# Attention blocks: the helper that keeps semaphore waits apart from the next instruction now uses a small VectorE/GpSimd add in place of a register add

A Trainium2 kernel in raw Bass, reviewed for correctness before it was run.

## The reference

~~~python
import numpy as np
import jax
import jax.numpy as jnp
def _softmax(x, axis=-1):
    return jax.nn.softmax(x, axis=axis)
def _gelu(x):
    return jax.nn.gelu(x, approximate=True)
def _silu(x):
    return jax.nn.silu(x)
def _sigmoid(x):
    return jax.nn.sigmoid(x)
def _layernorm(x, axis=-1, eps=1e-05):
    m = jnp.mean(x, axis=axis, keepdims=True)
    v = jnp.var(x, axis=axis, keepdims=True)
    return (x - m) / jnp.sqrt(v + eps)
def _scatter_add(tgt, idx, src, axis=0):
    return tgt.at[idx].add(src)
def _segment_sum(src, seg, n):
    return jax.ops.segment_sum(src, seg, n)
kernel_name = 'mk_decoder_postln_d1_seqx_r4_041e54'
def setup_inputs(seed: int=0):
    np.random.seed(seed)
    _w = jnp.asarray
    def _rec_inputs():
        import jax
        import jax.numpy as jnp
        _rk = jax.random.key(seed)
        x = 7.22e-05 + 1 * jax.random.normal(jax.random.fold_in(_rk, 1), (64, 128, 256), jnp.float32)
        _lenS = 128 - jax.random.randint(jax.random.fold_in(_rk, 7), (64,), 0, max(1, 128 // 4) + 1, jnp.int32)
        _lenS2 = 128 - jax.random.randint(jax.random.fold_in(_rk, 8), (64,), 0, max(1, 128 // 4) + 1, jnp.int32)
        _ctx_1024P = jax.random.normal(jax.random.fold_in(_rk, 11), (64, 16, 256), jnp.float32)
        _ctx_1024c = jax.random.dirichlet(jax.random.fold_in(_rk, 511), 0.3 * jnp.ones((16,), jnp.float32), (64, 128))
        _ctx_1024t = jnp.einsum('bsk,bkd->bsd', _ctx_1024c, _ctx_1024P)
        _ctx_1024t = _ctx_1024t * jax.lax.rsqrt(jnp.mean(jnp.square(_ctx_1024t)) + 1e-12) * 0.953939
        ctx_1024 = 4.13588e-05 + 0.999923 * (_ctx_1024t + 0.3 * jax.random.normal(jax.random.fold_in(_rk, 611), (64, 128, 256), jnp.float32))
        return (x, ctx_1024)
    x, ctx_1024 = _rec_inputs()
    def _L0_attn_setup():
        import jax, jax.numpy as jnp
        import numpy as np
        NUM_HEADS = 16
        N_EMBD = 256
        def alibi_bias(num_heads: int, seq_len: int) -> jnp.ndarray:
            pos = jnp.arange(seq_len, dtype=jnp.float32)
            dgrid = pos[None, :] - pos[:, None]
            slopes = 2.0 ** (-8.0 / num_heads * (jnp.arange(num_heads, dtype=jnp.float32) + 1.0))
            bias = slopes[:, None, None] * dgrid[None, :, :]
            return jnp.where(dgrid[None, :, :] > 0, -jnp.inf, bias)
        key = jax.random.key(seed)
        k1, k2, k3 = jax.random.split(key, 3)
        B, L, E = (2, 512, N_EMBD)
        x = jax.random.normal(k1, (B, L, E), dtype=jnp.float32)
        w_in = jax.random.normal(k2, (3 * E, E), dtype=jnp.float32) * 0.02
        w_out = jax.random.normal(k3, (E, E), dtype=jnp.float32) * 0.02
        return {'x': x, 'w_in': w_in, 'w_out': w_out}
    _L0_attn_all = _L0_attn_setup()
    _L0_attn_in = {k: v for k, v in _L0_attn_all.items() if k in ('w_in', 'w_out')}
    del _L0_attn_all
    def _L0_xattn_setup():
        import jax, jax.numpy as jnp
        import numpy as np
        B, S, D, H = (4, 512, 256, 16)
        DK = D // H
        def _split_heads(x):
            b, s, _ = x.shape
            return x.reshape(b, s, H, DK).transpose(0, 2, 1, 3)
        key = jax.random.key(seed)
        ks = jax.random.split(key, 8)
        scale = 1.0 / np.sqrt(D)
        return {'q': jax.random.normal(ks[0], (B, S, D), jnp.float32), 'k': jax.random.normal(ks[1], (B, S, D), jnp.float32), 'v': jax.random.normal(ks[2], (B, S, D), jnp.float32), 'Wq': jax.random.normal(ks[3], (D, D), jnp.float32) * scale, 'bq': jnp.zeros((D,), jnp.float32), 'Wk': jax.random.normal(ks[4], (D, D), jnp.float32) * scale, 'bk': jnp.zeros((D,), jnp.float32), 'Wv': jax.random.normal(ks[5], (D, D), jnp.float32) * scale, 'bv': jnp.zeros((D,), jnp.float32), 'Wo': jax.random.normal(ks[6], (D, D), jnp.float32) * scale, 'bo': jnp.zeros((D,), jnp.float32)}
    _L0_xattn_all = _L0_xattn_setup()
    _L0_xattn_in = {k: v for k, v in _L0_xattn_all.items() if k in ('Wq', 'bq', 'Wk', 'bk', 'Wv', 'bv', 'Wo', 'bo')}
    del _L0_xattn_all
    def _L0_ffn_setup():
        import jax, jax.numpy as jnp
        import numpy as np
        import math
        E = 8
        K = 2
        CF = 1.2
        D = 256
        H = 1024
        key = jax.random.key(seed)
        k0, k1, k2, k3 = jax.random.split(key, 4)
        B, T = (8, 512)
        x_btd = jax.random.normal(k0, (B, T, D), jnp.float32)
        Wr = jax.random.normal(k1, (D, E), jnp.float32) / np.sqrt(D)
        br = jnp.zeros((E,), jnp.float32)
        W1 = jax.random.normal(k2, (E, D, H), jnp.float32) / np.sqrt(D)
        b1 = jnp.zeros((E, H), jnp.float32)
        W2 = jax.random.normal(k3, (E, H, D), jnp.float32) / np.sqrt(H)
        b2 = jnp.zeros((E, D), jnp.float32)
        return dict(x_btd=x_btd, Wr=Wr, br=br, W1=W1, b1=b1, W2=W2, b2=b2)
    _L0_ffn_all = _L0_ffn_setup()
    _L0_ffn_in = {k: v for k, v in _L0_ffn_all.items() if k in ('Wr', 'br', 'W1', 'b1', 'W2', 'b2')}
    del _L0_ffn_all
    return {'x': x, 'ctx_1024': ctx_1024, 'L0_attn_w_in': _L0_attn_in['w_in'], 'L0_attn_w_out': _L0_attn_in['w_out'], 'L0_xattn_Wq': _L0_xattn_in['Wq'], 'L0_xattn_bq': _L0_xattn_in['bq'], 'L0_xattn_Wk': _L0_xattn_in['Wk'], 'L0_xattn_bk': _L0_xattn_in['bk'], 'L0_xattn_Wv': _L0_xattn_in['Wv'], 'L0_xattn_bv': _L0_xattn_in['bv'], 'L0_xattn_Wo': _L0_xattn_in['Wo'], 'L0_xattn_bo': _L0_xattn_in['bo'], 'L0_ffn_Wr': _L0_ffn_in['Wr'], 'L0_ffn_br': _L0_ffn_in['br'], 'L0_ffn_W1': _L0_ffn_in['W1'], 'L0_ffn_b1': _L0_ffn_in['b1'], 'L0_ffn_W2': _L0_ffn_in['W2'], 'L0_ffn_b2': _L0_ffn_in['b2']}
def reference(x, ctx_1024, L0_attn_w_in, L0_attn_w_out, L0_xattn_Wq, L0_xattn_bq, L0_xattn_Wk, L0_xattn_bk, L0_xattn_Wv, L0_xattn_bv, L0_xattn_Wo, L0_xattn_bo, L0_ffn_Wr, L0_ffn_br, L0_ffn_W1, L0_ffn_b1, L0_ffn_W2, L0_ffn_b2):
    import jax
    import jax.numpy as jnp
    def _L0_attn_ref(x, w_in, w_out):
        import jax, jax.numpy as jnp
        import numpy as np
        NUM_HEADS = 16
        N_EMBD = 256
        def alibi_bias(num_heads: int, seq_len: int) -> jnp.ndarray:
            pos = jnp.arange(seq_len, dtype=jnp.float32)
            dgrid = pos[None, :] - pos[:, None]
            slopes = 2.0 ** (-8.0 / num_heads * (jnp.arange(num_heads, dtype=jnp.float32) + 1.0))
            bias = slopes[:, None, None] * dgrid[None, :, :]
            return jnp.where(dgrid[None, :, :] > 0, -jnp.inf, bias)
        B, L, E = x.shape
        H = NUM_HEADS
        D = E // H
        qkv = jnp.einsum('ble,fe->blf', x, w_in)
        q, k, v = jnp.split(qkv, 3, axis=-1)
        def to_heads(t):
            return t.reshape(B, L, H, D).transpose(0, 2, 1, 3)
        q, k, v = (to_heads(q), to_heads(k), to_heads(v))
        scale = 1.0 / jnp.sqrt(jnp.asarray(D, dtype=x.dtype))
        scores = jnp.einsum('bhqd,bhkd->bhqk', q, k) * scale
        scores = scores + alibi_bias(H, L)[None]
        attn = jax.nn.softmax(scores, axis=-1)
        ctx = jnp.einsum('bhqk,bhkd->bhqd', attn, v)
        ctx = ctx.transpose(0, 2, 1, 3).reshape(B, L, E)
        return jnp.einsum('ble,fe->blf', ctx, w_out)
    def _L0_xattn_ref(q, k, v, Wq, bq, Wk, bk, Wv, bv, Wo, bo):
        import jax, jax.numpy as jnp
        import numpy as np
        B, S, D, H = (4, 512, 256, 16)
        DK = D // H
        def _split_heads(x):
            b, s, _ = x.shape
            return x.reshape(b, s, H, DK).transpose(0, 2, 1, 3)
        Q = _split_heads(q @ Wq + bq)
        K = _split_heads(k @ Wk + bk)
        V = _split_heads(v @ Wv + bv)
        scores = jnp.einsum('bhqd,bhkd->bhqk', Q, K)
        weights = jax.nn.softmax(scores, axis=-1)
        x = jnp.einsum('bhqk,bhkd->bhqd', weights, V)
        x = x.transpose(0, 2, 1, 3).reshape(q.shape[0], -1, D)
        return x @ Wo + bo
    def _L0_ffn_ref(x_btd, Wr, br, W1, b1, W2, b2):
        import jax, jax.numpy as jnp
        import numpy as np
        import math
        E = 8
        K = 2
        CF = 1.2
        D = 256
        H = 1024
        B, T, Dm = x_btd.shape
        N = B * T
        x = x_btd.reshape(N, Dm)
        cap = int(math.ceil(CF * N / E))
        probs = jax.nn.softmax(x @ Wr + br, axis=-1)
        gates, ids = jax.lax.top_k(probs, K)
        flat_ids = ids.reshape(-1)
        flat_g = gates.reshape(-1)
        M = N * K
        order = jnp.lexsort((-flat_g, flat_ids))
        s_ids = flat_ids[order]
        s_tok = (order // K).astype(jnp.int32)
        s_g = flat_g[order]
        counts = jnp.bincount(flat_ids, length=E)
        starts = jnp.concatenate([jnp.zeros((1,), counts.dtype), jnp.cumsum(counts)[:-1]])
        rank = jnp.arange(M) - starts[s_ids]
        valid = rank < cap
        pos = jnp.where(valid, s_ids * cap + rank, E * cap)
        disp_tok = jnp.zeros((E * cap + 1,), jnp.int32).at[pos].set(s_tok)[:E * cap]
        disp_g = jnp.zeros((E * cap + 1,), x.dtype).at[pos].set(s_g)[:E * cap]
        xg = x[disp_tok].reshape(E, cap, Dm)
        h = jax.nn.silu(jnp.einsum('ecd,edh->ech', xg, W1) + b1[:, None, :])
        out = jnp.einsum('ech,ehd->ecd', h, W2) + b2[:, None, :]
        gated = out * disp_g.reshape(E, cap, 1)
        y = jnp.zeros((N, Dm), x.dtype).at[disp_tok].add(gated.reshape(E * cap, Dm))
        return y.reshape(B, T, Dm)
    x = _layernorm(x + _L0_attn_ref(x, L0_attn_w_in, L0_attn_w_out), axis=-1)
    x = _layernorm(x + _L0_xattn_ref(x, ctx_1024, ctx_1024, L0_xattn_Wq, L0_xattn_bq, L0_xattn_Wk, L0_xattn_bk, L0_xattn_Wv, L0_xattn_bv, L0_xattn_Wo, L0_xattn_bo), axis=-1)
    x = _layernorm(x + _L0_ffn_ref(x, L0_ffn_Wr, L0_ffn_br, L0_ffn_W1, L0_ffn_b1, L0_ffn_W2, L0_ffn_b2), axis=-1)
    return x
_drawn_inputs = setup_inputs
def setup_inputs(seed=0):
    import zlib
    import numpy as np
    out = dict(_drawn_inputs(seed))
    spreads = {'L0_xattn_bq': (0.0, 0.1),
     'L0_xattn_bk': (0.0, 0.8),
     'L0_xattn_bv': (0.0, 0.1),
     'L0_xattn_bo': (0.0, 0.1),
     'L0_ffn_br': (0.0, 0.1),
     'L0_ffn_b1': (0.0, 0.317),
     'L0_ffn_b2': (0.0, 0.1)}
    factors = {}
    for name, (base, spread) in spreads.items():
        noise = np.random.default_rng([zlib.crc32(name.encode()), seed]).standard_normal(out[name].shape)
        drawn = base * np.exp(spread * noise) if base else spread * noise
        out[name] = jnp.asarray(drawn.astype(out[name].dtype))
    for name, factor in factors.items():
        out[name] = (out[name] * factor).astype(out[name].dtype)
    return out
~~~

## The kernel before

This version passed the check below.

Parts that the change does not touch are left out, as marked.

~~~python
import concourse.bass as bass
from concourse import mybir
from contextlib import ExitStack
FP32 = mybir.dt.float32
BF16 = mybir.dt.bfloat16
ALU = mybir.AluOpType
ACT = mybir.ActivationFunctionType
AX = mybir.AxisListType.X
P = 128
D = 256
H = 16
DK = D // H
NB = 4
G = NB * P
HALVES = D // P
HEADS_HALF = H // HALVES
QUADS = H // 4
VW = 32
RING = 4
EPS = 1e-5
def wait(eng, sem, value):
    if not isinstance(value, int) or value > 0:
        eng.wait_ge(sem, value)
def wait_apart(eng, scratch, *waits):
    for sem, value in waits:
        eng.wait_ge(sem, value)
    eng.reg_add(scratch, scratch, 1)
def attention_block(nc, causal, groups, x_in, ctx_in, x_out, w, consts):
    kv_own = ctx_in is not None
    n_tr = HALVES * (2 if kv_own else 1)
    n_proj = n_tr + 2 * HALVES
    n_b = n_proj + QUADS + HALVES
    n_c = 1 + QUADS + 4
    tag = "self_" if causal else "cross_"
    with ExitStack() as c:
        def sb(name, shape, dt=FP32):
            return c.enter_context(nc.sbuf_tensor(tag + name, shape, dt))
        def sem(name):
            return c.enter_context(nc.semaphore(tag + name))
        x = sb("x", [P, 2, NB, D])
        ctx = sb("ctx", [P, 2, NB, D]) if kv_own else x
        xT = sb("xT", [P, HALVES, G])
        cT = sb("cT", [P, HALVES, G]) if kv_own else xT
        q = sb("q", [P, HALVES, G])
        qm = sb("qm", [P, 2, H, G])
        k = sb("k", [P, 2, HALVES, G])
        v = sb("v", [P, 2, NB, H, VW])
        pr = sb("pr", [P, 2, 4, G])
        oq = sb("oq", [P, 2, G])
        on = sb("on", [P, NB, D])
        oT = sb("oT", [P, HALVES, G])
        y = sb("y", [P, 2, NB, D])
        wq = sb("wq", [P, HALVES, D])
        wk = sb("wk", [P, HALVES, D])
        wv = sb("wv", [P, HALVES, D])
        wo = sb("wo", [P, HALVES, D])
        sel = sb("sel", [P, H, P], BF16)
        mT = sb("mT", [P, G], BF16)
        ident = sb("ident", [P, P])
        ident_b = sb("ident_b", [P, P], BF16)
        head_mask = sb("head_mask", [P, HEADS_HALF])
        mx = sb("mx", [P, NB, H])
        m2 = sb("m2", [P, NB, 2 * H], BF16)
        rden = sb("rden", [P, NB, 4])
        stats = sb("stats", [P, NB, 6])
        mv = sb("mv", [P, NB, 2])
        rstd = sb("rstd", [P, NB])
        minus_half = sb("minus_half", [P, NB])
        if causal:
            bias_tab = sb("bias_tab", [P, H, P], BF16)
        if kv_own:
            bq = sb("bq", [P, HALVES])
            bk = sb("bk", [P, HALVES])
            bv = sb("bv", [P, D])
            bo = sb("bo", [P, D])
        A = [c.enter_context(nc.psum_tensor(f"{tag}A{i}", [P, G], FP32)) for i in range(RING)]
        B = [c.enter_context(nc.psum_tensor(f"{tag}B{i}", [P, G], FP32)) for i in range(2)]
        C = [c.enter_context(nc.psum_tensor(f"{tag}C{i}", [P, G], FP32)) for i in range(2)]
        const_in = sem("const_in")
        sel_in = sem("sel_in")
        table_in = sem("table_in")
        const_ready = sem("const_ready")
        x_loaded = [sem(f"x_loaded{i}") for i in range(2)]
        c_loaded = [sem(f"c_loaded{i}") for i in range(2)]
        y_stored = [sem(f"y_stored{i}") for i in range(2)]
        a_full = sem("a_full")
        b_full = sem("b_full")
        b_done = sem("b_done")
        c_full = sem("c_full")
        c_done = sem("c_done")
        max_done = sem("max_done")
        m2_ready = sem("m2_ready")
        exp_done = sem("exp_done")
        sel_done = sem("sel_done")
        qm_done = sem("qm_done")
        bo_added = sem("bo_added")
        stats_done = sem("stats_done")
        rstd_done = sem("rstd_done")
        y_ready = sem("y_ready")
        dve_chain = sem("dve_chain")
        pool_chain = sem("pool_chain")
        block = c.enter_context(nc.Block())
        def bx(g):
            if isinstance(g, int) and g == 0:
                return 0
            return n_proj + (g - 1) * n_b
        def b_oq(g, quad):
            last = isinstance(g, int) and g == groups - 1
            return n_proj + g * n_b + (0 if last else n_proj) + quad
        def b_ot(g, half):
            return b_oq(g, QUADS) + half
        def c_m(g):
            return 2 + g * n_c
        def c_on(g, quad):
            return c_m(g) + 1 + quad
        def c_v(g, i):
            if isinstance(g, int) and g == 0:
                return i
            return c_m(g - 1) + 1 + QUADS - 1 + i
        def c_on_last(g):
            last = isinstance(g, int) and g == groups - 1
            return c_m(g) + QUADS + (0 if last else 2)
        def c_out(g, i):
            return c_on_last(g) + 1 + i
        def c_quad(g, quad):
            return c_on(g, quad) if quad < QUADS - 1 else c_on_last(g)
        def bank(ring, g_par, index_of):
            return ring[index_of % 2]
        def steps(eng, first, body, last_first=False):
            body(0, 0)
            body(1, 1)
            with eng.Fori(1, groups // 2 - 1) as it:
                for par in range(2):
                    body(it * 2 + par, par)
# ... lines 135 to 181 left out
        CONST_N = 16 * (6 + (4 if kv_own else 0))
        @block.tensor
        def _(pe):
# ... lines 185 to 225 left out
            def score_max(g, par):
                for h in range(H):
# ... lines 228 to 231 left out
                    if h < RING:
                        wait(pe, exp_done, g * H - RING + h + 1)
                    else:
                        wait(pe, max_done, g * H + h - RING + 1)
# ... lines 236 to 254 left out
            def scores(g, par, quad):
                for h in range(4 * quad, 4 * quad + 4):
# ... lines 257 to 259 left out
                    if h >= RING:
                        wait(pe, exp_done, g * H + h - RING + 1)
                    b = A[h % RING]
                    nc.tensor.matmul(b[:, :], sel[:, h, :], mT[:, :], start=True, stop=False)
# ... lines 264 to 267 left out
            def weigh(g, par, quad):
                b_begin(b_oq(g, quad))
                wait(pe, sel_done if causal else exp_done, g * H + 4 * quad + 4)
                if quad == 0:
                    wait(pe, c_done, c_v(g, 1) + 1)
# ... lines 273 to 329 left out
        def _(act):
# ... lines 331 to 336 left out
                    for half in range(HALVES):
                        act.wait_ge(b_full, base + n + 1)
                        if not (isinstance(g, int) and g == 0):
                            wait(act, c_full, c_v(g - 1, 1) + 1)
                        nc.scalar.copy(dst[:, half, :], B[(pb + n) % 2][:, :]).then_inc(b_done, 1)
                        n += 1
                for half in range(HALVES):
                    act.wait_ge(b_full, base + n + 1)
                    wait(act, qm_done, g * H)
                    nc.scalar.activation(q[:, half, :], B[(pb + n) % 2][:, :], ACT.Identity,
                                         bias=bq[:, half:half + 1] if kv_own else 0.0,
                                         scale=1.0 if kv_own else DK ** -0.5).then_inc(b_done, 1)
                    n += 1
                for half in range(HALVES):
                    act.wait_ge(b_full, base + n + 1)
                    wait(act, a_full, (g - 1) * 2 * H)
                    nc.scalar.activation(k[:, par, half, :], B[(pb + n) % 2][:, :], ACT.Identity,
                                         bias=bk[:, half:half + 1] if kv_own else 0.0).then_inc(b_done, 1)
                    n += 1
            def exps(g, par, quad):
                if quad >= 2:
                    wait(act, b_full, b_oq(g, quad - 2) + 1)
                elif not (isinstance(g, int) and g == 0):
                    wait(act, b_full, b_oq(g - 1, quad + 2) + 1)
                for j in range(4):
                    h = 4 * quad + j
                    act.wait_ge(a_full, g * 2 * H + H + h + 1)
                    nc.scalar.activation(pr[:, quad % 2, j, :], A[h % RING][:, :], ACT.Exp).then_inc(exp_done, 1)
            def copy_quad(g, par, quad):
                act.wait_ge(b_full, b_oq(g, quad) + 1)
                if quad >= 2:
                    wait(act, c_full, c_quad(g, quad - 2) + 1)
                elif not (isinstance(g, int) and g == 0):
                    wait(act, c_full, c_quad(g - 1, quad + 2) + 1)
                b = B[(par_of(b_oq, g, par, 0) + quad) % 2]
                nc.scalar.copy(oq[:, quad % 2, :], b[:, :]).then_inc(b_done, 1)
            def copy_out(g, par):
                for half in range(HALVES):
                    act.wait_ge(b_full, b_ot(g, half) + 1)
                    if not (isinstance(g, int) and g == 0):
                        wait(act, c_full, c_out(g - 1, 1) + 1)
                    b = B[(par_of(b_ot, g, par, 0) + half) % 2]
                    nc.scalar.copy(oT[:, half, :], b[:, :]).then_inc(b_done, 1)
            copy_in(0, 0)
            def step(g, par):
                if not (isinstance(g, int) and g == groups - 1):
                    copy_in(g + 1, 1 - par)
                exps(g, par, 0)
                for quad in range(1, QUADS):
                    exps(g, par, quad)
                    copy_quad(g, par, quad - 1)
                copy_quad(g, par, QUADS - 1)
                copy_out(g, par)
            steps(act, 0, step)
        @block.vector
        def _(dve):
            chain = {"n": 0, "base": 0}
            scratch = dve.alloc_register(tag + "dve_scratch")
            dve.reg_mov(scratch, 0)
            def link(ins):
                chain["n"] += 1
                ins.then_inc(dve_chain, 1)
                dve.wait_ge(dve_chain, chain["base"] + chain["n"])
            if not causal:
                nc.vector.memset(mT[:, :], 0.0)
            nc.vector.memset(v[:, 0], 0.0)
            link(nc.vector.memset(v[:, 1], 0.0))
            nc.vector.memset(v[:, 0, :, :, DK:DK + 1], 1.0)
            nc.vector.memset(v[:, 1, :, :, DK:DK + 1], 1.0)
            nc.vector.memset(minus_half[:, :], -0.5)
            dve.wait_ge(const_in, CONST_N)
            nc.vector.tensor_copy(ident_b[:], ident[:])
            dve.wait_ge(sel_in, 16)
            if causal:
                dve.wait_ge(table_in, 32)
                nc.vector.tensor_copy(mT[:, :], qm[:, 1, 8, :])
                nc.vector.tensor_copy(bias_tab[:].rearrange("p h k -> p (h k)"),
                                      qm[:, 1, 4:8, :].rearrange("p a b -> p (a b)"))
            nc.vector.tensor_copy(sel[:].rearrange("p h k -> p (h k)"),
                                  qm[:, 1, 0:4, :].rearrange("p a b -> p (a b)")).then_inc(const_ready, 1)
            START = chain["n"]
            def mask_q(g, par):
                for h in range(H):
                    half = h // HEADS_HALF
                    if h % HEADS_HALF == 0:
                        dve.wait_ge(b_done, bx(g) + n_tr + half + 1)
                        if h == 0 and not (isinstance(g, int) and g < 2):
                            dve.wait_ge(a_full, (g - 1) * 2 * H)
                    nc.vector.tensor_scalar(qm[:, par, h, :], q[:, half, :],
                                            head_mask[:, h % HEADS_HALF:h % HEADS_HALF + 1], None,
                                            ALU.mult).then_inc(qm_done, 1)
            def take_v(g, par):
                for i in range(2):
                    dve.wait_ge(c_full, c_v(g, i) + 1)
                    if not (isinstance(g, int) and g < 2):
                        wait(dve, b_full, b_oq(g - 2, QUADS - 1) + 1)
                    b = C[(par_of(c_v, g, par, 0) + i) % 2]
                    out = v[:, par, 2 * i:2 * i + 2, :, 0:DK]
                    src = b[:, :].rearrange("p (n h d) -> p n h d", n=2, h=H)
                    if kv_own:
                        ins = nc.vector.tensor_tensor(
                            out, src, bv[:, :].rearrange("p (h d) -> p h d", h=H).unsqueeze(1).to_broadcast([P, 2, H, DK]), ALU.add)
                    else:
                        ins = nc.vector.tensor_copy(out, src)
                    ins.then_inc(c_done, 1)
            def maxes(g, par):
                for h in range(H):
                    dve.wait_ge(a_full, g * 2 * H + h + 1)
                    nc.vector.tensor_reduce(mx[:, :, h], A[h % RING][:, :].rearrange("p (n k) -> p n k", n=NB), AX,
                                            ALU.max).then_inc(max_done, 1)
                dve.wait_ge(max_done, (g + 1) * H)
                wait(dve, c_full, c_m(g - 1) + 1) if not (isinstance(g, int) and g == 0) else None
                link(nc.vector.tensor_copy(m2[:, :, 0:H], mx[:, :, :]))
                nc.vector.tensor_tensor(m2[:, :, H:2 * H], mx[:, :, :], m2[:, :, 0:H], ALU.subtract).then_inc(m2_ready, 1)
            def take_max(g, par):
                dve.wait_ge(c_full, c_m(g) + 1)
                b = C[par_of(c_m, g, par)]
                nc.vector.tensor_copy(mT[0:2 * H, :], b[0:2 * H, :].bitcast(BF16)[:, 0:G]).then_inc(c_done, 1)
            def normalise_quad(g, par, quad):
                dve.wait_ge(c_full, c_quad(g, quad) + 1)
                b = C[par_of(c_quad, g, par, quad)][:, :].rearrange("p (n j d) -> p n j d", n=NB, j=4)
                wait(dve, c_done, c_quad(g, quad))
                link(nc.vector.reciprocal(rden[:, :, :], b[:, :, :, DK]))
                if quad == 0 and not (isinstance(g, int) and g == 0):
                    dve.wait_ge(b_full, b_ot(g - 1, 1) + 1)
                out = on[:, :, quad * 4 * DK:(quad + 1) * 4 * DK].rearrange("p n (j d) -> p n j d", j=4)
                nc.vector.tensor_tensor(out, b[:, :, :, 0:DK], rden[:, :, :].unsqueeze(3).to_broadcast([P, NB, 4, DK]),
                                        ALU.mult).then_inc(c_done, 1)
            def residual(g, par):
                for i in range(2):
                    dve.wait_ge(c_full, c_out(g, i) + 1)
                    if i == 0:
                        if kv_own:
                            dve.wait_ge(bo_added, g + 1)
                        if not (isinstance(g, int) and g < 2):
                            dve.wait_ge(y_stored[par], (g - par) * 8)
                    b = C[par_of(c_out, g, par, i)]
                    nc.vector.tensor_tensor(y[:, par, 2 * i:2 * i + 2, :].rearrange("p n d -> p (n d)"), b[:, :],
                                            x[:, par, 2 * i:2 * i + 2, :].rearrange("p n d -> p (n d)"),
                                            ALU.add).then_inc(c_done, 1)
            def layernorm_stats(g, par):
                dve.wait_ge(c_done, c_out(g, 1) + 1)
                for n in range(NB):
                    ins = nc.vector.bn_stats(stats[:, n, :], y[:, par, n, :])
                ins.then_inc(dve_chain, 1)
                chain["n"] += 1
                waits = [(dve_chain, chain["base"] + chain["n"])]
                if not (isinstance(g, int) and g == 0):
                    waits.append((rstd_done, g))
                wait_apart(dve, scratch, *waits)
                for n in range(NB):
                    ins = nc.vector.bn_aggr(mv[:, n, :], stats[:, n, :])
                ins.then_inc(stats_done, 1)
            def layernorm_apply(g, par):
                dve.wait_ge(stats_done, g + 1)
                dve.wait_ge(rstd_done, g + 1)
                for n in range(NB):
                    ins = nc.vector.tensor_scalar(y[:, par, n, :], y[:, par, n, :], mv[:, n, 0:1], rstd[:, n:n + 1],
                                                  ALU.subtract, ALU.mult)
                ins.then_inc(y_ready, 1)
            mask_q(0, 0)
            take_v(0, 0)
            def step(g, par):
                first = isinstance(g, int) and g == 0
                last = isinstance(g, int) and g == groups - 1
                links = 1 + QUADS + 1
                chain["base"], chain["n"] = START + g * links - (0 if first else 1), 0
                maxes(g, par)
                if not first:
                    layernorm_stats(g - 1, 1 - par)
                take_max(g, par)
                if not first:
                    layernorm_apply(g - 1, 1 - par)
                if not last:
                    mask_q(g + 1, 1 - par)
                for quad in range(QUADS - 1):
                    normalise_quad(g, par, quad)
                if not last:
                    take_v(g + 1, 1 - par)
                normalise_quad(g, par, QUADS - 1)
                residual(g, par)
                if last:
                    layernorm_stats(g, par)
                    layernorm_apply(g, par)
            steps(dve, 0, step)
        @block.gpsimd
        def _(pool):
            pool.wait_ge(const_in, CONST_N)
            pool.wait_ge(const_ready, 1)
            scratch = pool.alloc_register(tag + "pool_scratch")
            pool.reg_mov(scratch, 0)
            def clear_future(g, par):
                for h in range(H):
                    wait_apart(pool, scratch, (exp_done, g * H + h + 1))
                    t = pr[:, (h // 4) % 2, h % 4, :].rearrange("p (n k) -> p n k", n=NB)
                    nc.gpsimd.affine_select(out=t, in_=t, compare_op=ALU.is_ge, fill=0.0, base=0,
                                            pattern=[[0, NB], [1, P]], channel_multiplier=-1).then_inc(sel_done, 1)
            def add_bo(g, par):
                pool.wait_ge(b_full, bx(g) + HALVES)
                nc.gpsimd.tensor_tensor(x[:, par], x[:, par], bo[:, :].unsqueeze(1).to_broadcast([P, NB, D]),
                                        ALU.add).then_inc(bo_added, 1)
            def inverse_deviation(g, chained):
                waits = [(stats_done, g + 1)]
                if not (isinstance(g, int) and g == 0):
                    waits.append((y_ready, g))
                wait_apart(pool, scratch, *waits)
                nc.gpsimd.tensor_scalar(rstd[:, :], mv[:, :, 1], EPS, None, ALU.add).then_inc(pool_chain, 1)
                pool.wait_ge(pool_chain, g + 1)
                nc.gpsimd.tensor_tensor(rstd[:, :], rstd[:, :], minus_half[:, :], ALU.pow).then_inc(rstd_done, 1)
            def step(g, par):
                last = isinstance(g, int) and g == groups - 1
                if kv_own:
                    add_bo(g, par)
                if not (isinstance(g, int) and g == 0):
                    inverse_deviation(g - 1, 0)
                if causal:
                    clear_future(g, par)
                if last:
                    inverse_deviation(g, 0)
            steps(pool, 0, step)
I32 = mybir.dt.int32
E = 8
HID = 1024
HT = HID // P
BITS = 30
def logits_block(nc, tiles, x2_dram, x2, wr_dram, br_dram, ident_dram, logits):
    groups = tiles // NB
    with ExitStack() as c:
        ident = c.enter_context(nc.sbuf_tensor("lg_ident", [P, P], FP32))
        wr = c.enter_context(nc.sbuf_tensor("lg_wr", [P, HALVES, E], FP32))
        br = c.enter_context(nc.sbuf_tensor("lg_br", [P, E], FP32))
        xT = c.enter_context(nc.sbuf_tensor("lg_xT", [P, 2, HALVES, G], FP32))
        tb = [c.enter_context(nc.psum_tensor(f"lg_T{i}", [P, G], FP32)) for i in range(4)]
        lb = [c.enter_context(nc.psum_tensor(f"lg_L{i}", [P, NB, E], FP32)) for i in range(2)]
        const_in = c.enter_context(nc.semaphore("lg_const_in"))
        x_loaded = [c.enter_context(nc.semaphore(f"lg_x_loaded{i}")) for i in range(4)]
        t_full = c.enter_context(nc.semaphore("lg_t_full"))
        a_copied = c.enter_context(nc.semaphore("lg_a_copied"))
        d_copied = c.enter_context(nc.semaphore("lg_d_copied"))
        l_full = c.enter_context(nc.semaphore("lg_l_full"))
        l_done = c.enter_context(nc.semaphore("lg_l_done"))
        block = c.enter_context(nc.Block())
        @block.sync
        def _(sp):
            sp.dma_start(ident[:], ident_dram).then_inc(const_in, 16)
            sp.dma_start(wr[:], wr_dram.rearrange("(t p) n -> p t n", p=P)).then_inc(const_in, 16)
            sp.dma_start(br[:], br_dram.rearrange("(a n) -> a n", a=1).to_broadcast([P, E])).then_inc(const_in, 16)
            for g in range(groups):
                if g >= 4:
                    sp.wait_ge(x_loaded[g % 4], 16 * (g // 4))
                sp.dma_start(x2[:, g * NB:(g + 1) * NB, :],
                             x2_dram[g * G:(g + 1) * G, :].rearrange("(b p) n -> p b n", p=P)).then_inc(x_loaded[g % 4], 16)
        @block.tensor
        def _(pe):
            pe.wait_ge(const_in, 48)
            def logits_of(g):
                pe.wait_ge(a_copied, g + 1)
                pe.wait_ge(d_copied, g + 1)
                if g >= 2:
                    pe.wait_ge(l_done, g - 1)
                for n in range(NB):
                    for t in range(HALVES):
                        last = nc.tensor.matmul(lb[g % 2][:, n, :], xT[:, g % 2, t, n * P:(n + 1) * P], wr[:, t, :],
# ... lines 600 to 623 left out
        def _(dve):
            def take(g):
                dve.wait_ge(l_full, g + 1)
                nc.vector.tensor_tensor(logits[:, g * NB:(g + 1) * NB, :], lb[g % 2][:, :, :],
                                        br[:, :].unsqueeze(1).to_broadcast([P, NB, E]), ALU.add).then_inc(l_done, 1)
            dve.wait_ge(const_in, 48)
            for g in range(groups):
# ... lines 631 to 637 left out
def route_block(nc, tiles, cap, logits, x2, xg_dram, gates, slots, consts):
    dump = E * cap
    CH = P // E
    F = tiles * P // CH
    TJ = F // P
    with ExitStack() as c:
        def sb(name, shape, dt=FP32):
            return c.enter_context(nc.sbuf_tensor("rt_" + name, shape, dt))
        def sem(name):
            return c.enter_context(nc.semaphore("rt_" + name))
# ... lines 648 to 677 left out
        bt = c.enter_context(nc.psum_tensor("rt_T", [P, G], FP32))
        bc = c.enter_context(nc.psum_tensor("rt_C", [P, 8], FP32))
# ... lines 680 to 711 left out
        def _(dve):
# ... lines 713 to 725 left out
            dve.wait_ge(act_done, 1)
            link(v.tensor_reduce(col2[:], pr[:], AX, ALU.add))
            link(v.reciprocal(col[:], col2[:]))
            link(v.tensor_tensor(pr[:], pr[:], wide(col[:]), ALU.mult))
# ... lines 730 to 732 left out
            for kth, chosen in enumerate((first, second)):
# ... lines 734 to 738 left out
                if kth == 0:
                    link(v.scalar_tensor_tensor(gm[:], chosen[:], -2.0, pr[:], ALU.mult, ALU.add))
                    link(v.tensor_reduce(gates[:, 1, :], gm[:], AX, ALU.max))
            link(v.tensor_tensor(eq[:], first[:], second[:], ALU.add))
            link(v.tensor_tensor(cand[:], pr[:], eq[:], ALU.mult))
            by_run = "p (c j) e -> p j e c"
            for j in range(TJ):
                ins = v.scalar_tensor_tensor(runs[:, j], eq[:].rearrange(by_run, j=TJ)[:, j], -1.0,
                                             cand[:].rearrange(by_run, j=TJ)[:, j], ALU.add, ALU.add)
            ins.then_inc(routed, 1)
            dve.wait_ge(pe_done, 1)
            link(v.tensor_copy(gt[:], bt[:]))
            base = n[0]
            with dve.Fori(0, BITS) as i:
                v.tensor_tensor(tryv[:], thr[:], bit[:], ALU.bitwise_or).then_inc(dve_done, 1)
                dve.wait_ge(dve_done, i * 4 + (base + 1))
                v.tensor_scalar(junk[:], gt[:], tryv[:].bitcast(FP32), 0.0, ALU.is_ge, ALU.add,
                                accum_out=cnt[:]).then_inc(counted, 1)
                dve.wait_ge(total, i + 1)
# ... lines 758 to 766 left out
            link(v.tensor_scalar(equal[:], gt[:], t, None, ALU.is_equal))
            link(v.tensor_tensor_scan(sc_a[:], ones[:], above[:], 0.0, ALU.mult, ALU.add))
            link(v.tensor_tensor_scan(sc_e[:], ones[:], equal[:], 0.0, ALU.mult, ALU.add))
            v.tensor_copy(tot[:, 0:1], sc_a[:, F - 1:F])
            link(v.tensor_copy(tot[:, 1:2], sc_e[:, F - 1:F]))
            v.engine_nop().then_inc(routed, 1) if False else v.memset(junk[:, 0:1], 0.0).then_inc(routed, 1)
            dve.wait_ge(pe_done, 2)
            link(v.tensor_copy(off[:], bc[:, 2:4]))
            link(v.tensor_scalar(need[:], bc[:, 4:5], -1.0, float(cap), ALU.mult, ALU.add))
            link(v.scalar_tensor_tensor(sc_e[:], sc_e[:], off[:, 1:2], equal[:], ALU.add, ALU.subtract))
            link(v.scalar_tensor_tensor(sc_a[:], sc_a[:], off[:, 0:1], above[:], ALU.add, ALU.subtract))
            link(v.scalar_tensor_tensor(equal[:], sc_e[:], need[:, 0:1], equal[:], ALU.is_lt, ALU.mult))
            link(v.scalar_tensor_tensor(sc_a[:], sc_e[:], need[:, 0:1], sc_a[:], ALU.min, ALU.add))
            link(v.tensor_tensor(equal[:], equal[:], above[:], ALU.add))
            v.scalar_tensor_tensor(gt[:], sc_a[:], ebase[:, 0:1], equal[:], ALU.add, ALU.mult).then_inc(routed, 1)
            dve.wait_ge(pe_done, 3)
            for j in range(TJ):
                ins = v.tensor_copy(st[:].rearrange(by_run, j=TJ)[:, j], bt[:].rearrange("p (j e c) -> p j e c", j=TJ, e=E)[:, j])
            link(ins)
            for kth, chosen in enumerate((first, second)):
                link(v.tensor_tensor(cand[:], chosen[:], st[:], ALU.mult))
                link(v.tensor_reduce(col[:], cand[:], AX, ALU.add))
                link(v.tensor_scalar(slots[:, kth, :], col[:], float(dump), None, ALU.add))
            v.memset(junk[:, 0:1], 0.0).then_inc(routed, 1)
        @block.gpsimd
        def _(pool):
            pool.wait_ge(routed, 5)
            for t in range(tiles):
                for kth in range(2):
                    nc.gpsimd.indirect_dma_start(xg_dram, bass.IndirectOffsetOnAxis(ap=slots[:, kth, t:t + 1], axis=0),
                                                 x2[:, t, :], None, bounds_check=dump - 1,
                                                 oob_is_err=False).then_inc(scattered, 16)
            pool.wait_ge(scattered, 32 * tiles)
def experts_block(nc, cap, xg_dram, og_dram, w, ident_dram):
    CHUNK = 4 * P
    chunks = [(s, min(CHUNK, cap - s)) for s in range(0, cap, CHUNK)]
    NC = len(chunks)
    UP = 4
# ... lines 805 to 809 left out
    with ExitStack() as c:
        def sb(name, shape, dt=FP32):
            return c.enter_context(nc.sbuf_tensor("ex_" + name, shape, dt))
        def sem(name):
            return c.enter_context(nc.semaphore("ex_" + name))
# ... lines 815 to 823 left out
        T = [c.enter_context(nc.psum_tensor(f"ex_T{i}", [P, G], FP32)) for i in range(2)]
        U = [c.enter_context(nc.psum_tensor(f"ex_U{i}", [P, G], FP32)) for i in range(UP)]
        Dn = [c.enter_context(nc.psum_tensor(f"ex_D{i}", [P, D], FP32)) for i in range(2)]
# ... lines 827 to 832 left out
        block = c.enter_context(nc.Block())
        def pairwise(eng, body):
            def pair(e0):
                for j in range(2):
                    for ch in range(NC):
                        body(e0 + j, j, ch)
            pair(0)
            with eng.Fori(1, pairs - 1) as it:
                pair(it * 2)
            pair(E - 2)
# ... lines 843 to 965 left out
        def _(dve):
# ... lines 967 to 974 left out
            def take_o(e, j, ch):
# ... lines 976 to 981 left out
                for b, (off, n) in enumerate(tiles_of[ch]):
                    idx = o_before(e, ch) + b
                    dve.wait_ge(d_full, idx + 1)
                    nc.vector.tensor_tensor(o[0:n, pr, b, :], Dn[(j * per_e + before[ch] + b) % 2][0:n, :],
                                            b2[0:n, j, :], ALU.add).then_inc(d_done, 1)
            take_x(0, 0, 0)
            def body(e, j, ch):
# ... lines 989 to 996 left out
def combine_block(nc, tiles, cap, x2, gates, slots, og_dram, out_dram):
    dump = E * cap
    groups = tiles // NB
    R = 3
    with ExitStack() as c:
        def sb(name, shape, dt=FP32):
            return c.enter_context(nc.sbuf_tensor("cb_" + name, shape, dt))
        def sem(name):
            return c.enter_context(nc.semaphore("cb_" + name))
# ... lines 1006 to 1019 left out
        def _(sp):
# ... lines 1021 to 1026 left out
            sp.wait_ge(stored, 16 * groups)
        @block.gpsimd
        def _(pool):
            nc.gpsimd.memset(minus_half[:], -0.5)
            nc.gpsimd.memset(zero[:], 0.0).then_inc(ready, 1)
            pool.wait_ge(zeroed, 16)
            def gather(g):
                if g >= R:
                    pool.wait_ge(summed, g - R + 1)
                for n in range(NB):
                    for kth in range(2):
                        t = g * NB + n
                        nc.gpsimd.indirect_dma_start(r[:, g % R, kth, n, :], None, og_dram,
                                                     bass.IndirectOffsetOnAxis(ap=slots[:, kth, t:t + 1], axis=0),
                                                     bounds_check=dump).then_inc(gathered[g % R], 16)
            def inverse_deviation(g):
                pool.wait_ge(stats_done, g + 1)
                if g >= 2:
                    pool.wait_ge(y_ready, g - 1)
                nc.gpsimd.tensor_scalar(shift[:, g % 2], mv[:, g % 2, :, 0], -1.0, None, ALU.mult)
                nc.gpsimd.tensor_scalar(rstd[:, g % 2], mv[:, g % 2, :, 1], EPS, None, ALU.add).then_inc(pool_chain, 1)
                pool.wait_ge(pool_chain, 2 * g + 1)
                pool.wait_ge(ready, 1)
                nc.gpsimd.tensor_tensor(rstd[:, g % 2], rstd[:, g % 2], minus_half[:], ALU.pow).then_inc(pool_chain, 1)
                pool.wait_ge(pool_chain, 2 * g + 2)
                nc.gpsimd.tensor_tensor(shift[:, g % 2], shift[:, g % 2], rstd[:, g % 2], ALU.mult).then_inc(rstd_done, 1)
            for g in range(groups):
                gather(g)
# ... lines 1055 to 1059 left out
        def _(dve):
# ... lines 1061 to 1065 left out
            for g in range(groups):
                dve.wait_ge(gathered[g % R], 16 * 2 * NB * (g // R + 1))
                for kth in range(2):
                    for n in range(NB):
                        t = g * NB + n
                        ins = nc.vector.scalar_tensor_tensor(x2[:, t, :], r[:, g % R, kth, n, :], gates[:, kth, t:t + 1],
                                                             x2[:, t, :], ALU.mult, ALU.add)
                    if kth == 0:
                        link(ins)
# ... lines 1075 to 1095 left out
def fill_block(nc, dram, rows):
    with ExitStack() as c:
        n = 8
        z = c.enter_context(nc.sbuf_tensor("fill_z", [P, n * D], FP32))
        made = c.enter_context(nc.semaphore("fill_made"))
        filled = c.enter_context(nc.semaphore("fill_filled"))
# ... lines 1102 to 1119 left out
def decoder_layer(nc, ins, out):
# ... lines 1121 to 1124 left out
    x1 = nc.dram_tensor("x1", [tokens, D], FP32, kind="Internal").ap()
    x2d = nc.dram_tensor("x2", [tokens, D], FP32, kind="Internal").ap()
    xg = nc.dram_tensor("xg", [E * cap, D], FP32, kind="Internal").ap()
    og = nc.dram_tensor("og", [E * cap + 1, D], FP32, kind="Internal").ap()
# ... lines 1129 to 1133 left out
    with ExitStack() as c:
        x2 = c.enter_context(nc.sbuf_tensor("x2_sb", [P, tiles, D], FP32))
        logits = c.enter_context(nc.sbuf_tensor("logits", [P, tiles, E], FP32))
        gates = c.enter_context(nc.sbuf_tensor("gates", [P, 2, tiles], FP32))
        slots = c.enter_context(nc.sbuf_tensor("slots", [P, 2, tiles], I32))
# ... lines 1139 to 1142 left out
def tables(tokens):
# ... lines 1144 to 1170 left out
    iota8 = np.tile(np.arange(E, dtype=np.float32) - E, (P, 1))
# ... lines 1172 to 1175 left out
def kernel(**inputs):
# ... lines 1177 to 1194 left out
    for name, v in arrays.items():
        v = _np.ascontiguousarray(v)
        feed["in_" + name] = v
        ins[name] = nc.dram_tensor("in_" + name, v.shape, _mybir.dt.from_np(v.dtype), kind="ExternalInput").ap()
    out = nc.dram_tensor("out", (b * s, d), _mybir.dt.float32, kind="ExternalOutput").ap()
# ... lines 1200 to 1203 left out
~~~

## The change

Some instructions (`bn_aggr`, `affine_select`, the GpSimd `tensor_scalar`) should not carry the semaphore waits themselves, so `wait_apart` places a cheap instruction between the waits and the real work. The change swaps the register add for a one-column `tensor_tensor` on the same engine. It works on the small SBUF tiles `scratch_v` and `scratch_p`, reading column 1 and writing column 0. The tiles are zeroed once by VectorE, and the two register allocations go away.

~~~diff
--- before.py
+++ after.py
@@ -20,12 +20,12 @@
 EPS = 1e-5
 def wait(eng, sem, value):
     if not isinstance(value, int) or value > 0:
         eng.wait_ge(sem, value)
-def wait_apart(eng, scratch, *waits):
+def wait_apart(engine, scratch, *waits):
     for sem, value in waits:
-        eng.wait_ge(sem, value)
-    eng.reg_add(scratch, scratch, 1)
+        engine.wait_ge(sem, value)
+    engine.tensor_tensor(scratch[:, 0:1], scratch[:, 1:2], scratch[:, 1:2], ALU.add)
 def attention_block(nc, causal, groups, x_in, ctx_in, x_out, w, consts):
     kv_own = ctx_in is not None
     n_tr = HALVES * (2 if kv_own else 1)
     n_proj = n_tr + 2 * HALVES
@@ -65,8 +65,10 @@
         stats = sb("stats", [P, NB, 6])
         mv = sb("mv", [P, NB, 2])
         rstd = sb("rstd", [P, NB])
         minus_half = sb("minus_half", [P, NB])
+        scratch_v = sb("scratch_v", [P, 2])
+        scratch_p = sb("scratch_p", [P, 2])
         if causal:
             bias_tab = sb("bias_tab", [P, H, P], BF16)
         if kv_own:
             bq = sb("bq", [P, HALVES])
@@ -390,10 +392,8 @@
             steps(act, 0, step)
         @block.vector
         def _(dve):
             chain = {"n": 0, "base": 0}
-            scratch = dve.alloc_register(tag + "dve_scratch")
-            dve.reg_mov(scratch, 0)
             def link(ins):
                 chain["n"] += 1
                 ins.then_inc(dve_chain, 1)
                 dve.wait_ge(dve_chain, chain["base"] + chain["n"])
@@ -403,8 +403,10 @@
             link(nc.vector.memset(v[:, 1], 0.0))
             nc.vector.memset(v[:, 0, :, :, DK:DK + 1], 1.0)
             nc.vector.memset(v[:, 1, :, :, DK:DK + 1], 1.0)
             nc.vector.memset(minus_half[:, :], -0.5)
+            nc.vector.memset(scratch_v[:, :], 0.0)
+            nc.vector.memset(scratch_p[:, :], 0.0)
             dve.wait_ge(const_in, CONST_N)
             nc.vector.tensor_copy(ident_b[:], ident[:])
             dve.wait_ge(sel_in, 16)
             if causal:
@@ -482,9 +484,9 @@
                 chain["n"] += 1
                 waits = [(dve_chain, chain["base"] + chain["n"])]
                 if not (isinstance(g, int) and g == 0):
                     waits.append((rstd_done, g))
-                wait_apart(dve, scratch, *waits)
+                wait_apart(nc.vector, scratch_v, *waits)
                 for n in range(NB):
                     ins = nc.vector.bn_aggr(mv[:, n, :], stats[:, n, :])
                 ins.then_inc(stats_done, 1)
             def layernorm_apply(g, par):
@@ -522,13 +524,11 @@
         @block.gpsimd
         def _(pool):
             pool.wait_ge(const_in, CONST_N)
             pool.wait_ge(const_ready, 1)
-            scratch = pool.alloc_register(tag + "pool_scratch")
-            pool.reg_mov(scratch, 0)
             def clear_future(g, par):
                 for h in range(H):
-                    wait_apart(pool, scratch, (exp_done, g * H + h + 1))
+                    wait_apart(nc.gpsimd, scratch_p, (exp_done, g * H + h + 1))
                     t = pr[:, (h // 4) % 2, h % 4, :].rearrange("p (n k) -> p n k", n=NB)
                     nc.gpsimd.affine_select(out=t, in_=t, compare_op=ALU.is_ge, fill=0.0, base=0,
                                             pattern=[[0, NB], [1, P]], channel_multiplier=-1).then_inc(sel_done, 1)
             def add_bo(g, par):
@@ -538,9 +538,9 @@
             def inverse_deviation(g, chained):
                 waits = [(stats_done, g + 1)]
                 if not (isinstance(g, int) and g == 0):
                     waits.append((y_ready, g))
-                wait_apart(pool, scratch, *waits)
+                wait_apart(nc.gpsimd, scratch_p, *waits)
                 nc.gpsimd.tensor_scalar(rstd[:, :], mv[:, :, 1], EPS, None, ALU.add).then_inc(pool_chain, 1)
                 pool.wait_ge(pool_chain, g + 1)
                 nc.gpsimd.tensor_tensor(rstd[:, :], rstd[:, :], minus_half[:, :], ALU.pow).then_inc(rstd_done, 1)
             def step(g, par):
~~~

## The check

The check is the build for the chip, then a run in the instruction-level simulator with its race detector on. The run must end, and the outputs must be finite and agree with the reference within bounds. The ways it can end:

A. it passes
B. a data race: two accesses to the same memory (SBUF, PSUM or DRAM) that nothing orders, a PSUM bank conflict among them
C. a semaphore race: a wait that different increments can meet, or an increment or clear that is not ordered with a wait and can change what the wait sees
D. deadlock or hang: instructions wait on each other for ever, whether the build finds the cycle, the simulator stops, or the run times out
E. NaN or inf turns up in an output or on the way
F. wrong values: finite, but they differ from the reference by more than the check allows
G. a read of memory that was never written or still holds another tile's data, or an access out of bounds
H. the build refuses the kernel: no space, an operand or instruction that the hardware rules do not allow, or a check of the builder such as low-precision accumulation
I. the chip stops the program with an error

## The review, before the run

The carrier used to touch only a register. It now reads and writes SBUF, so it becomes a party to every memory hazard.

**Initialisation.** VectorE zeroes both tiles before the `sel` copy that ends in `.then_inc(const_ready, 1)`, and GpSimd starts with `pool.wait_ge(const_ready, 1)`. This is the path `minus_half` already uses. VectorE first uses `scratch_v` in `layernorm_stats(0, ...)` at step 1, after several `link` waits that cover the memset. No read is uninitialised, and the sum is 0 + 0.

**Read against write.** The carrier reads `scratch[:, 1:2]` and writes `scratch[:, 0:1]`. The bytes are disjoint, so it has no RAW or WAR against an earlier carrier.

**Write against write, VectorE.** There is one carrier per group. Between two of them come the links in `maxes` and `normalise_quad`, which wait on `dve_chain` increments of later VectorE instructions. Ordered.

**Write against write, GpSimd, `inverse_deviation`.** After the carrier, `tensor_scalar` increments `pool_chain` and `pool.wait_ge(pool_chain, g + 1)` follows. That wait closes the carrier too. The cross block uses only this path, so it is safe.

**Write against write, GpSimd, `clear_future`.** This place deserves the least trust. In the self block, 16 iterations per group each do `wait_apart(nc.gpsimd, scratch_p, (exp_done, g * H + h + 1))` and then `affine_select(...).then_inc(sel_done, 1)`. All 16 carriers write the same `scratch_p[:, 0:1]`.

GpSimd never waits on `sel_done` or any other semaphore of its own inside that loop. The only wait is on ScalarE's `exp_done`. Take heads 0 and 1 of group 0: `exp_done` reaches 2 once two `Exp` activations finish. Those wait on `a_full`, and nothing there depends on GpSimd's head 0.

Within a group, a chain back through `sel_done` exists only two quads later: `weigh` waits `sel_done`, raises `b_full`, and `exps` waits `b_oq(g, quad - 2) + 1`. Heads inside a quad, and neighbouring quads of one group, are ordered by program order alone. With 16 groups of 512 tokens that is 256 such writes.

The old loop had no such pair, since an `affine_select` shares its slice of `pr` only with heads two or more quads away, which that chain orders, and a register add touches no memory.

The VectorE code elsewhere in the file says a semaphore is wanted even inside one engine. `link(nc.vector.memset(v[:, 1], 0.0))` sits before the memsets of column `DK`, which is a pure write-after-write on VectorE. `wait(dve, c_done, c_quad(g, quad))` guards the reuse of `rden`, a write after a read on one engine. The Trainium skill's "GPSIMD Engine Reference" says that a Pool instruction's completion does not hold back the next one. On silicon each core would rewrite its own partitions with the same zero, so values would survive. A detector that needs a happens-before edge would still report the pair. If it accepts in-order same-engine writes, the version passes.

**Semaphore counts.** The carrier increments nothing, so `dve_chain` (`links = 1 + QUADS + 1`), `pool_chain`, `sel_done` and `stats_done` keep their totals. No new wait is added, so no new deadlock.

**Ordering of the guarded work.** Waits precede the carrier, and `bn_aggr`, `affine_select` or `tensor_scalar` follow it in the same queue. The exp-to-select and stats-to-aggregate orders hold.

**Build.** The positional arguments match other `tensor_tensor` calls on both engines. Register-valued waits ahead of `tensor_tensor` already occur in `add_bo` and `residual`. SBUF grows by 16 bytes of data per partition on about 173 KiB in the cross block, under the roughly 208 KiB usable. All operands start at partition 0.

**Numerics.** No real tensor changes.

Chances: A 0.31, B 0.58, C 0.02, D 0.02, E 0.005, F 0.01, G 0.015, H 0.035, I 0.005.

Forecast: B

## The result

The version failed with a data race.

~~~text
RaceCondition: Single-core race (core 0)
WRITE(self_scratch_p) without proper synchronization with prior op WRITE(self_scratch_p) which is Pool instruction #6, but this WRITE is only synchronized with Pool instructions through #4.
Prior Instruction I-3900 :  PL TensorTensor wait:S[self_exp_done]>=1 out=[dt.float32@self_scratch_p_set:[[2, 128], [1, 1]]] in=[dt.float32@self_scratch_p_set+1:[[2, 128], [1, 1]], dt.float32@self_scratch_p_set+1:[[2, 128], [1, 1]]] op=AluOpType.add 
Current Instruction I-3903 :  PL TensorTensor wait:S[self_exp_done]>=2 out=[dt.float32@self_scratch_p_set:[[2, 128], [1, 1]]] in=[dt.float32@self_scratch_p_set+1:[[2, 128], [1, 1]], dt.float32@self_scratch_p_set+1:[[2, 128], [1, 1]]] op=AluOpType.add 
~~~

## The repair

A later version passed the same check. Against the failing version:

~~~diff
--- before.py
+++ after.py
@@ -18,19 +18,21 @@
 VW = 32
 RING = 4
 EPS = 1e-5
 def wait(eng, sem, value):
     if not isinstance(value, int) or value > 0:
         eng.wait_ge(sem, value)
 def wait_apart(engine, scratch, *waits):
     for sem, value in waits:
         engine.wait_ge(sem, value)
-    engine.tensor_tensor(scratch[:, 0:1], scratch[:, 1:2], scratch[:, 1:2], ALU.add)
+    tile, turn = scratch
+    turn[0] = turn[0] % (tile.shape[1] - 1) + 1
+    engine.tensor_tensor(tile[:, turn[0]:turn[0] + 1], tile[:, 0:1], tile[:, 0:1], ALU.add)
 def attention_block(nc, causal, groups, x_in, ctx_in, x_out, w, consts):
     kv_own = ctx_in is not None
     n_tr = HALVES * (2 if kv_own else 1)
     n_proj = n_tr + 2 * HALVES
     n_b = n_proj + QUADS + HALVES
     n_c = 1 + QUADS + 4
     tag = "self_" if causal else "cross_"
     with ExitStack() as c:
         def sb(name, shape, dt=FP32):
@@ -60,20 +62,20 @@
         ident_b = sb("ident_b", [P, P], BF16)
         head_mask = sb("head_mask", [P, HEADS_HALF])
         mx = sb("mx", [P, NB, H])
         m2 = sb("m2", [P, NB, 2 * H], BF16)
         rden = sb("rden", [P, NB, 4])
         stats = sb("stats", [P, NB, 6])
         mv = sb("mv", [P, NB, 2])
         rstd = sb("rstd", [P, NB])
         minus_half = sb("minus_half", [P, NB])
-        scratch_v = sb("scratch_v", [P, 2])
-        scratch_p = sb("scratch_p", [P, 2])
+        scratch_v = (sb("scratch_v", [P, 9]), [0])
+        scratch_p = (sb("scratch_p", [P, 65]), [0])
         if causal:
             bias_tab = sb("bias_tab", [P, H, P], BF16)
         if kv_own:
             bq = sb("bq", [P, HALVES])
             bk = sb("bk", [P, HALVES])
             bv = sb("bv", [P, D])
             bo = sb("bo", [P, D])
         A = [c.enter_context(nc.psum_tensor(f"{tag}A{i}", [P, G], FP32)) for i in range(RING)]
         B = [c.enter_context(nc.psum_tensor(f"{tag}B{i}", [P, G], FP32)) for i in range(2)]
@@ -398,20 +400,20 @@
                 ins.then_inc(dve_chain, 1)
                 dve.wait_ge(dve_chain, chain["base"] + chain["n"])
             if not causal:
                 nc.vector.memset(mT[:, :], 0.0)
             nc.vector.memset(v[:, 0], 0.0)
             link(nc.vector.memset(v[:, 1], 0.0))
             nc.vector.memset(v[:, 0, :, :, DK:DK + 1], 1.0)
             nc.vector.memset(v[:, 1, :, :, DK:DK + 1], 1.0)
             nc.vector.memset(minus_half[:, :], -0.5)
-            nc.vector.memset(scratch_v[:, :], 0.0)
-            nc.vector.memset(scratch_p[:, :], 0.0)
+            nc.vector.memset(scratch_v[0][:, :], 0.0)
+            nc.vector.memset(scratch_p[0][:, :], 0.0)
             dve.wait_ge(const_in, CONST_N)
             nc.vector.tensor_copy(ident_b[:], ident[:])
             dve.wait_ge(sel_in, 16)
             if causal:
                 dve.wait_ge(table_in, 32)
                 nc.vector.tensor_copy(mT[:, :], qm[:, 1, 8, :])
                 nc.vector.tensor_copy(bias_tab[:].rearrange("p h k -> p (h k)"),
                                       qm[:, 1, 4:8, :].rearrange("p a b -> p (a b)"))
             nc.vector.tensor_copy(sel[:].rearrange("p h k -> p (h k)"),
~~~

## Which parts matter

Each of these was run through the same check:

- only the part of the repair at lines 27 to 27 (from `engine.tensor_tensor(scratch[:, 0:1], scratch[:, 1:2], scratch[:, 1:2]`) of the failing version: was refused by the build ("ValueError: too many values to unpack (expected 2) /   line 135, in steps: body(1, 1) /   line 510, in step: layernorm_stats(g - 1, 1 - par)")
- only the part of the repair at lines 407 to 408 (from `nc.vector.memset(scratch_v[:, :], 0.0)`) of the failing version: was refused by the build ("IndexError: too many indices for AP: access pattern is 1-dimensional, but 2 were indexed /   line 1200, in kernel: decoder_layer(nc, ins, out) /   line 1130, in decoder_layer: attention_block(nc, True, groups, ins["x"], None, x1,")
- the repair without its part at lines 69 to 70 (from `scratch_v = sb("scratch_v", [P, 2])`) of the failing version: was refused by the build ("IndexError: too many indices for AP: access pattern is 1-dimensional, but 2 were indexed /   line 1202, in kernel: decoder_layer(nc, ins, out) /   line 1132, in decoder_layer: attention_block(nc, True, groups, ins["x"], None, x1,")

## Why

**The fault.** It comes from two lines. The helper's new carrier always writes one fixed column:

`engine.tensor_tensor(scratch[:, 0:1], scratch[:, 1:2], scratch[:, 1:2], ALU.add)`

The loop in `clear_future` calls it once per head:

`wait_apart(nc.gpsimd, scratch_p, (exp_done, g * H + h + 1))`

**How the message arises.** With g = 0, h = 0 the wait is `exp_done` >= 1. With h = 1 it is >= 2. The tool's two instructions carry exactly these waits, so they are the carriers of heads 0 and 1 of group 0 in the self block. Both write `scratch_p[:, 0:1]`.

The second waits only for ScalarE's second `Exp`, and nothing on that path needs GpSimd to have finished head 0's carrier. The tool says this directly: the later write is synchronised with Pool instructions through #4, and the earlier write is #6. Program order on GpSimd was not accepted as an ordering.

The register add in the passing version touched no memory, and each `affine_select` has its own slice of `pr` until a later quad. No such pair existed before the change.

**The nearest real ordering.** Within a group it lies two quads back; between groups the `stats_done` and `pool_chain` waits in `inverse_deviation` come between. `weigh` waits `sel_done`, and `exps` waits `b_oq(g, quad - 2) + 1`, or quad + 2 of the previous group, on `b_full`. The line that raises `b_full` is left out. On that chain, the last head of a quad leaves up to seven earlier head carriers uncovered.

**The repair.** Column 0 is now only read, and writes rotate through the other columns:

`turn[0] = turn[0] % (tile.shape[1] - 1) + 1`

`scratch_p` has 64 write columns. The counter advances while the code is built, so a `Fori` body repeats its own columns on every trip. In the self block:
- Groups 0 and 1 use 16 + 17 = 33 carriers.
- The loop body, which covers two groups, uses 34.
- Within one traced stretch of 64 carriers no column repeats.
- From trip to trip a column returns after 34 carriers, two groups later, well past the two-quad ordering.

Neighbouring carriers therefore no longer share bytes, and a reused column has a semaphore chain behind it. This removes the unordered pair rather than hiding it. The waits themselves are unchanged.

**What the partial runs decide.** Each was refused by the build. The new helper line without the tuples fails to unpack. The `[0]` memsets without the tuples index a bare tile wrongly. The tuples' absence from an otherwise full repair fails the same way. So the three places depend on each other as written, but no run isolates the race. By reading, the write rotation and the wider `scratch_p` remove it, and the memset edits only follow the new tuple.

**Not settled.** The message names one race, so it is not shown whether the old two-column `scratch_v`, or the cross block's `scratch_p`, would also have been reported. The links and `pool_chain` waits between their carriers suggest not. The width 65 is not shown to be necessary; no other rotated width is shown. What Pool instructions #4 and #5 are is not shown.

## On a chip

Probably only the checker objects. The Trainium skill's "GPSIMD Engine Reference" says each core serves its own 16 partitions of every instruction and goes on to the next once its share is done, so each byte is rewritten by the same core, and by the code the value is always 0 + 0 and nothing reads the written column. No chip run is shown.

## The review in hindsight

The review forecast B and named the right pair. The deciding step was to treat the carrier as a memory access, list its writers, and ask what GpSimd waits on inside `clear_future`: "GpSimd never waits on `sel_done` or any other semaphore of its own inside that loop." It worked this out for heads 0 and 1 of group 0, the two instructions in the message.

It left 0.31 on A because it was unsure whether in-order writes on one engine count as ordered. Its own evidence, the `link` between the zero memsets of `v` and the memsets of its column `DK`, already pointed to the answer.

One harmless slip: the cross block's "about 173 KiB" is about 172.6 thousand bytes of data, which is roughly 168.5 KiB. The conclusion that it fits does not change.

## What to carry to other kernels

When a filler or spacing instruction changes from a register operation to one that writes SBUF, list every pair of its own writes and find the semaphore between them. In this check, program order on GpSimd does not order two writes to the same bytes, even when the value is the same and nobody reads it. If scratch is rotated to avoid this, count the reuse distance with loops included, because a build-time counter repeats the same columns on each trip of a device loop.
